# A change to a kernel

A Trainium2 kernel in raw Bass. Each change is traced through the code before it is run; then its result is given, and at the end why.

## The inputs

From the reference program:

~~~python
kernel_name = 'mk_decoder_postln_d1_seqx_r4_ed4d60'
~~~

The reference program's inputs, by name, type and shape:

~~~text
x: float32 [4, 512, 256]
ctx_1024: float32 [4, 512, 256]
L0_attn_Wq: float32 [256, 256]
L0_attn_Wk: float32 [256, 256]
L0_attn_Wv: float32 [256, 256]
L0_attn_Wo: float32 [256, 256]
L0_attn_gamma: float32 [16]
L0_ffn_weight: float32 [256, 256]
L0_ffn_bias: float32 [256]
~~~

## The kernel

This version passes the check below. Parts that the changes do not touch are left out, as marked.

~~~python
import concourse.bass as bass
from concourse import mybir
from contextlib import ExitStack
F32, F32R, BF16, I16 = mybir.dt.float32, mybir.dt.float32r, mybir.dt.bfloat16, mybir.dt.int16
ALU = mybir.AluOpType
ACT = mybir.ActivationFunctionType
AX = mybir.AxisListType
B, S, E, H = 4, 512, 256, 16
D = E // H
P = 128
T = S // P
C = E // P
HC = H // C
SCALE = D ** -0.5
EPS = 1e-5
FP8_MAX = 448.0
Q_PIECE = (0, 0, 0, 1, 1, 2)
K_PIECE = (0, 1, 2, 0, 1, 0)
BLOCKS = len(Q_PIECE)
NORM = BLOCKS * D
ONES = NORM + 6
WAYS = 2
SCORES = 3 * H // WAYS
SLOTS = 8
GROUP = 4
PACK = 1280
KEY_AT = {3: 0, 2: 512, 0: 896, 1: 1024}
CTX_AT = {0: 0, 1: 512, 3: 896, 2: 1024}
TWO_ONES = 1.0 + 0x3F80 * 2.0 ** -23
def past(n):
    return n + 1
def head(n):
    g, q = n // GROUP, n % GROUP
    return HC * (g // 2) + 2 * q + g % 2
def decoder_layer(nc, x, ctx_in, Wq, Wk, Wv, Wo, gamma, weight, bias, out):
    es = ExitStack()
    with es:
        def sb(name, shape, dt=F32):
            return es.enter_context(nc.sbuf_tensor(name, shape, dt))
        def ps(name, shape):
            return es.enter_context(nc.psum_tensor(name, shape, F32))
        def sem(name):
            return es.enter_context(nc.semaphore(name))
        x_rows = x.rearrange("b (t p) e -> p (b t) e", p=P)
        ctx_rows = ctx_in.rearrange("b (t p) e -> p (b t) e", p=P)
        out_rows = out.rearrange("b (t p) e -> p (b t) e", p=P)
        piece_dram = nc.dram_tensor("piece_dram", [B * 2 * C, P, 3, S], BF16).ap()
        norm_dram = nc.dram_tensor("norm_dram", [B * 2, H, 3, S], BF16).ap()
        w_low = {n: sb(n + "_low", [P, C, E], F32R) for n in ("wq", "wk", "wv")}
        wo_sb = sb("wo_sb", [P, C, E])
        ident = sb("ident", [P, P])
# ... lines 52 to 63 left out
        xT_low = sb("xT_low", [P, C, S], F32R)
        w_high = {n: sb(n + "_high", [P, C, E], F32R) for n in ("wq", "wk", "wv")}
        cT = sb("cT", [P, C, S])
        piece = sb("piece", [P, 4, 3, S], BF16)
        rest = sb("rest", [P, 4, S])
        square = sb("square", [P, 4, S])
        n_piece = sb("n_piece", [P, 3, S], BF16)
        n_rest = sb("n_rest", [P, S])
        q_stack = sb("q_stack", [P, H, S], BF16)
        k_stack = sb("k_stack", [P, H, S], BF16)
        v_sb = sb("v_sb", [P, T, H, 2 * D])
        e_sb = sb("e_sb", [P, SLOTS, PACK])
        gram = sb("gram", [P, PACK])
# ... lines 77 to 95 left out
        s_ps = [ps(f"s_ps{i}", [P, 2 * S]) for i in range(WAYS)]
        z_ps = ps("z_ps", [P, S])
        o_ps = ps("o_ps", [P, S])
# ... lines 99 to 107 left out
        piece_st = [sem(f"piece_st{u}") for u in range(4)]
        norm_st = sem("norm_st")
        stack_ld = [sem(f"stack_ld{c}") for c in range(C)]
        norm_ld = [sem(f"norm_ld{c}") for c in range(C)]
        out_st = sem("out_st")
        ones_set = sem("ones_set")
        k_ones_set = sem("k_ones_set")
        const_pool = sem("const_pool")
# ... lines 116 to 121 left out
        cT_mm = sem("cT_mm")
        gram_mm = sem("gram_mm")
        qk_mm = sem("qk_mm")
        exp_free = sem("exp_free")
        wo_mm = sem("wo_mm")
        xat_mm = sem("xat_mm")
        x2T_mm = sem("x2T_mm")
        wT_mm = sem("wT_mm")
        ffn_mm = sem("ffn_mm")
        xT_act = sem("xT_act")
        piece1 = sem("piece1")
        squared = sem("squared")
        piece2 = sem("piece2")
        norm1 = sem("norm1")
        norm2 = sem("norm2")
        exp_done = sem("exp_done")
        oT_act = sem("oT_act")
        cT_act = sem("cT_act")
# ... lines 140 to 145 left out
        w_tops = sem("w_tops")
        w_parts = sem("w_parts")
        rest_dve = sem("rest_dve")
        piece3 = sem("piece3")
        norm_rest = sem("norm_rest")
        norm3 = sem("norm3")
        clamped = sem("clamped")
        cT_dve = sem("cT_dve")
        added = sem("added")
# ... lines 155 to 185 left out
        def _(sp):
# ... lines 187 to 193 left out
            def cell_of(pb, u):
                return bass.ds(4 * pb + 2 * (u % 2) + u // 2, 1)
            def store(pb, u):
                sp.wait_ge(piece2, 4 * pb + u + 1)
                sp.wait_ge(piece3, 4 * pb + u + 1)
                sp.dma_start(piece_dram[cell_of(pb, u)].rearrange("a p i s -> p (a i) s"), piece[:, u]).then_inc(piece_st[u], 16)
            def load(pb, u, first):
                side, c = u % 2, u // 2
                if u == 0:
                    sp.wait_ge(ones_set, 1)
                    sp.wait_ge(k_ones_set, 1)
                if not first:
                    sp.wait_ge(qk_mm, SCORES * (pb - 1) + SCORES // 2 * (c + 1))
                sp.wait_ge(piece_st[u], 16 * (pb + 1))
                stack, pieces = ((q_stack, Q_PIECE), (k_stack, K_PIECE))[side]
                src = piece_dram[cell_of(pb, u)].rearrange("a (h d) i s -> i d (a h) s", d=D)
                for r, i in enumerate(pieces):
                    sp.dma_start(stack[r * D:(r + 1) * D, c * HC:(c + 1) * HC, :], src[i]).then_inc(stack_ld[c], 16)
            def norms_out(pb):
                sp.wait_ge(norm2, pb + 1)
                sp.wait_ge(norm3, pb + 1)
                cell = bass.ds(2 * pb, 2)
                for c in range(C):
                    for side in range(2):
                        at = 64 * c + 32 * side
                        sp.dma_start(norm_dram[cell].rearrange("(w a) h i s -> w h (a i) s", w=2)[side, c * HC:(c + 1) * HC],
                                     n_piece[at:at + HC]).then_inc(norm_st, 16)
            def norms_back(pb, c):
                sp.wait_ge(norm_st, 64 * (pb + 1))
                src = norm_dram[bass.ds(2 * pb, 2)].rearrange("(w a) h i s -> w i (a h) s", w=2)
                for side, stack in enumerate((q_stack, k_stack)):
                    sp.dma_start(stack[NORM + 3 * side:NORM + 3 * side + 3, c * HC:(c + 1) * HC, :],
                                 src[side, :, c * HC:(c + 1) * HC]).then_inc(norm_ld[c], 16)
            def residual(b):
                sp.wait_ge(added, past(4 * b))
                sp.dma_start(x_res[:], x_rows[:, bass.ds(T * b, T), :]).then_inc(x_res_ld, 16)
            def rows_in(n):
                sp.wait_ge(xT_mm, 2 * n + 2)
                sp.dma_start(x_in[:], x_rows[:, bass.ds(T * (n + 1), T), :]).then_inc(x_in_ld, 16)
            def context_in(n):
                sp.wait_ge(cT_mm, 2 * n)
                sp.dma_start(c_in[:], ctx_rows[:, bass.ds(T * n, T), :]).then_inc(c_in_ld, 16)
# ... lines 236 to 266 left out
        def _(pe):
            mm, tr = nc.tensor.matmul, nc.tensor.transpose
            def x_transposed(pb, c, close):
                pe.wait_ge(x_in_ld, 16 * (pb + 1))
                if close:
                    pe.wait_ge(added, past(4 * (pb - 2) + c + 1))
                elif pb == 1:
                    pe.wait_ge(gram_act, 3 - c)
                for t in range(T):
                    last = tr(m_ps[c][:, t * P:(t + 1) * P], x_in[:, t, c * P:(c + 1) * P], ident[:])
                last.then_inc(xT_mm, 1)
            def project(pb, u, bank, close):
                side, c = u % 2, u // 2
                if u == 0:
                    pe.wait_ge(x_parts, 2 * pb + 2)
                elif bank is m_ps[1] and u == 2:
                    if close:
                        pe.wait_ge(added, past(4 * (pb - 2) + 4))
                    else:
                        pe.wait_ge(squared, 4 * pb + 2)
                        pe.wait_ge(rest_dve, 4 * pb + 2)
                elif bank is m_ps[0] and u == 3:
                    if close:
                        pe.wait_ge(x2T_act, past(pb - 1))
                    else:
                        pe.wait_ge(squared, 4 * pb + 1)
                        pe.wait_ge(rest_dve, 4 * pb + 1)
                name = ("wq", "wk")[side]
                n = 0
                for k in range(C):
                    for w, a in ((w_high[name], xT_high), (w_high[name], xT_low), (w_low[name], xT_high)):
                        last = mm(bank[:, 0:S], w[:, k, c * P:(c + 1) * P], a[:, k, :],
                                  start=(n == 0), stop=(n == 3 * C - 1))
                        n += 1
                last.then_inc(proj_mm, 1)
            def norms(pb, close, bank=m_ps[1]):
                pe.wait_ge(squared, 4 * pb + 4)
                pe.wait_ge(rest_dve, 4 * pb + 4)
                if close:
                    pe.wait_ge(x2T_dve, past(pb - 1))
                for c in range(C):
                    for side in range(2):
                        at = 64 * c + 32 * side
                        last = mm(bank[at:at + 32, :], norm_w[:, c, :], square[:, 2 * c + side, :], start=True, stop=True)
                last.then_inc(norm_mm, 1)
            def values(pb, n, first=False):
                if n == 0 and not first:
                    pe.wait_ge(norm_rest, pb + 1)
                    pe.wait_ge(gram_act, 3 * pb)
                for t in (2 * n, 2 * n + 1):
                    i = 0
                    for k in range(C):
                        for a, w in ((xT_high, w_high["wv"]), (xT_high, w_low["wv"]), (xT_low, w_high["wv"])):
                            last = mm(m_ps[n][:, (t % 2) * E:(t % 2 + 1) * E], a[:, k, t * P:(t + 1) * P],
                                      w[:, k, :], start=(i == 0), stop=(i == 3 * C - 1))
                            i += 1
                last.then_inc(v_mm, 1)
            def ctx_transposed(n, c, prep, first=False):
                pe.wait_ge(c_in_ld, 16 * (n + 1))
                if first:
                    pe.wait_ge(v_act, c + 1)
                elif not prep:
                    pe.wait_ge((x2T_act, x2T_dve)[c], past(n))
                elif c == 0:
                    pe.wait_ge(squared, 4 * n + 8)
                    pe.wait_ge(rest_dve, 4 * n + 8)
                else:
                    pe.wait_ge(norm_rest, n + 2)
                for t in range(T):
                    last = tr(m_ps[c][:, t * P:(t + 1) * P], c_in[:, t, c * P:(c + 1) * P], ident[:])
                last.then_inc(cT_mm, 1)
            def context_gram(n, i):
                if i == 0:
                    pe.wait_ge(cT_act, n + 1)
                    pe.wait_ge(cT_dve, n + 1)
                if i == 2:
                    pe.wait_ge(gram_act, 3 * n + 1)
                for j in ((0,), (1, 3), (2,))[i]:
                    w, at = S - P * j, CTX_AT[j] - i * S
                    for k in range(C):
                        last = mm(m_ps[i % 2][:, at:at + w], cT[:, k, j * P:(j + 1) * P],
                                  cT[:, k, j * P:S], start=(k == 0), stop=(k == C - 1))
                last.then_inc(gram_mm, 1)
            def distances(b, p, parts=(0, 1, 2), first=False):
                if p in (0, HC // 2) and 0 in parts:
                    c = p // (HC // 2)
                    pe.wait_ge(norm_ld[c], 32 * (b + 1))
                    pe.wait_ge(stack_ld[c], 32 * BLOCKS * (b + 1))
                for i in parts:
                    if not (first and p == 0):
                        pe.wait_ge(exp_done, SCORES * b + 3 * (p - 1) + i + 1)
                    for h, j in ((i, 3), (i, 2), (i, 0)) if i < 2 else ((0, 1), (1, 1)):
                        w, n = P * (j + 1), head(2 * p + h)
                        dst = s_ps[h][:, KEY_AT[j]:KEY_AT[j] + w] if i < 2 else z_ps[:, h * w:(h + 1) * w]
                        last = mm(dst, k_stack[:, n, j * P:(j + 1) * P], q_stack[:, n, 0:w], start=True, stop=True)
                    last.then_inc(qk_mm, 1)
            def attend(b, g, js=(3, 2, 1, 0)):
                if js[0] == 3:
                    pe.wait_ge(masked, H * b + GROUP * (g + 1))
                    if g == 0:
                        pe.wait_ge(v_act, 2 * b + 2)
                        pe.wait_ge(oT_act, past(2 * b))
                    if g == 2:
                        pe.wait_ge(oT_act, past(2 * b + 1))
                for j in js:
                    w = P * (j + 1)
                    for q in range(GROUP):
                        slot = (GROUP * g + q) % SLOTS
                        last = mm(o_ps[32 * q:32 * q + 32, 0:w], v_sb[:, j, head(GROUP * g + q), :], e_sb[:, slot, KEY_AT[j]:KEY_AT[j] + w],
                                  start=(g % 2 == 0 and j == 3), stop=(g % 2 == 1 and j == 0))
                if js[-1] == 0:
                    last.then_inc(exp_free, 1)
            def project_out(b, p, scores):
                if scores:
                    pe.wait_ge(v_act, 2 * b + 3 + p)
                else:
                    pe.wait_ge(gram_act, 3 * b + 3)
                pe.wait_ge(oT_act, past(2 * b + 2))
                for t in (2 * p, 2 * p + 1):
                    for c in range(C):
                        last = mm(m_ps[p][:, (t % 2) * E:(t % 2 + 1) * E], oT[:, c, t * P:(t + 1) * P],
                                  wo_sb[:, c, :], start=(c == 0), stop=(c == C - 1))
                last.then_inc(wo_mm, 1)
            def attend_context(b, p, prep):
                if p == 0:
                    pe.wait_ge(gram_masked, b + 1)
                if prep:
                    pe.wait_ge(squared, 4 * b + 9 + p)
                    pe.wait_ge(rest_dve, 4 * b + 9 + p)
                for t in (2 * p, 2 * p + 1):
                    pe.wait_ge(normed, 8 * b + t + 1)
                    for j in range(t + 1):
                        at = CTX_AT[j] + P * (t - j)
                        last = mm(m_ps[p][:, (t % 2) * E:(t % 2 + 1) * E], gram[:, at:at + P], x1[:, j, :],
                                  start=(j == 0), stop=(j == t))
                last.then_inc(xat_mm, 1)
            def x2_transposed(b, c, prep):
                if prep and c == 1:
                    pe.wait_ge(squared, 4 * b + 11)
                    pe.wait_ge(rest_dve, 4 * b + 11)
                pe.wait_ge(normed, 8 * b + 8)
                for t in range(T):
                    last = tr(m_ps[c][:, t * P:(t + 1) * P], x2[:, t, c * P:(c + 1) * P], ident[:])
                last.then_inc(x2T_mm, 1)
            def period(n, close, scores, prep):
# ... lines 412 to 416 left out
                if close:
                    project_out(n - 1, 0, scores)
                if scores:
                    distances(n, 2, (0,))
                if close:
                    project_out(n - 1, 1, scores)
                if scores:
                    distances(n, 2, (1, 2))
                    distances(n, 3, (0,))
                    attend(n, 0, (3,))
                if prep:
                    x_transposed(n + 1, 0, True)
                if scores:
                    distances(n, 3, (1,))
                if prep:
                    x_transposed(n + 1, 1, True)
                if scores:
                    attend(n, 0, (2, 1, 0))
                    distances(n, 3, (2,))
                if prep:
                    project(n + 1, 0, m_ps[0], True)
                    project(n + 1, 1, m_ps[1], True)
                if scores:
                    distances(n, 4, (0, 1))
                if close:
                    attend_context(n - 1, 0, prep)
                    attend_context(n - 1, 1, prep)
                if scores:
                    distances(n, 4, (2,))
                    distances(n, 5, (0, 1))
                    attend(n, 1, (3, 2))
                    distances(n, 5, (2,))
                if prep:
                    project(n + 1, 2, m_ps[1], True)
                if scores:
                    attend(n, 1, (1, 0))
                if close:
                    x2_transposed(n - 1, 0, prep)
                if scores:
                    distances(n, 6, (0,))
                if prep:
                    project(n + 1, 3, m_ps[0], True)
                if close:
                    x2_transposed(n - 1, 1, prep)
                if scores:
                    distances(n, 6, (1, 2))
                    distances(n, 7, (0,))
                if prep:
                    norms(n + 1, True)
                if scores:
                    ctx_transposed(n, 0, prep)
                    distances(n, 7, (1, 2))
                    attend(n, 2, (3,))
                    ctx_transposed(n, 1, prep)
                    attend(n, 2, (2, 1, 0))
# ... lines 472 to 499 left out
            last.then_inc(wT_mm, 1)
            project(1, 0, m_ps[0], False)
            project(1, 1, m_ps[1], False)
            distances(0, 0, (0, 1), first=True)
            pe.wait_ge(wT_dve, 1)
            distances(0, 0, (2,), first=True)
            distances(0, 1)
            distances(0, 2, (0, 1))
            project(1, 2, m_ps[1], False)
            distances(0, 2, (2,))
            distances(0, 3, (0,))
            project(1, 3, m_ps[0], False)
            distances(0, 3, (1, 2))
            distances(0, 4, (0,))
            attend(0, 0)
            distances(0, 4, (1,))
            norms(1, False)
            distances(0, 4, (2,))
            distances(0, 5, (0, 1))
            attend(0, 1, (3, 2))
            distances(0, 5, (2,))
            attend(0, 1, (1, 0))
            distances(0, 6)
            distances(0, 7)
            attend(0, 2)
# ... lines 525 to 547 left out
        def _(act):
            act_fn = nc.scalar.activation
            def x_transposed(pb, c):
                act.wait_ge(xT_mm, 2 * pb + c + 1)
                act.wait_ge(v_mm, 2 * pb)
                act_fn(xT_high[:, c, :], m_ps[c][:], ACT.Copy).then_inc(xT_act, 1)
# ... lines 554 to 557 left out
            def w_top(name, loaded, n):
                act.wait_ge(loaded, n)
                act_fn(w_high[name][:], w_raw[name], ACT.Copy).then_inc(w_tops, 1)
            def pieces(pb, u, bank):
                act.wait_ge(proj_mm, 4 * pb + u + 1)
                act.wait_ge(piece_st[u], 16 * pb)
                if u % 2 == 0:
                    act_fn(piece[:, u, 0, :], bank[:, 0:S], ACT.Copy, scale=q_scale[:, u // 2:u // 2 + 1]).then_inc(piece1, 1)
                else:
                    act_fn(piece[:, u, 0, :], bank[:, 0:S], ACT.Copy).then_inc(piece1, 1)
                act.wait_ge(norm_mm, pb)
                act_fn(square[:, u, :], bank[:, 0:S], ACT.Square).then_inc(squared, 1)
            def piece_2(pb, u):
                act.wait_ge(rest_dve, 4 * pb + u + 1)
                act_fn(piece[:, u, 1, :], rest[:, u, :], ACT.Copy).then_inc(piece2, 1)
            def norm_1(pb, bank=m_ps[1]):
                act.wait_ge(norm_mm, pb + 1)
                act.wait_ge(norm_st, 64 * pb)
                act_fn(n_piece[:, 0, :], bank[:], ACT.Copy).then_inc(norm1, 1)
            def norm_2(pb):
                act.wait_ge(norm_rest, pb + 1)
                act_fn(n_piece[:, 1, :], n_rest[:], ACT.Copy).then_inc(norm2, 1)
            def exps(b, p, parts=(0, 1, 2)):
                slot = 2 * p % SLOTS
                for i in parts:
                    act.wait_ge(qk_mm, SCORES * b + 3 * p + i + 1)
                    if p % 2 == 0 and i == 0:
                        act.wait_ge(exp_free, 4 * b + p // 2 + 1)
                    if i < 2:
                        act_fn(e_sb[:, slot + i, 0:2 * S], s_ps[i][:], ACT.Exp).then_inc(exp_done, 1)
                    else:
                        act_fn(e_sb[:, slot:slot + 2, 2 * S:PACK], z_ps[:].rearrange("p (h s) -> p h s", h=2),
                               ACT.Exp).then_inc(exp_done, 1)
            def heads_out(b, c):
                act.wait_ge(exp_free, 4 * b + 2 * c + 4)
                act.wait_ge(wo_mm, past(2 * b))
                act_fn(oT[:, c, :], o_ps[:], ACT.Copy).then_inc(oT_act, 1)
            def ctx_transposed(pb):
                act.wait_ge(cT_mm, 2 * pb + 1)
                act.wait_ge(gram_mm, 3 * pb)
                act_fn(cT[:, 0, :], m_ps[0][:], ACT.Copy).then_inc(cT_act, 1)
            def context_gram(pb, n):
                if n == 0:
                    act.wait_ge(xat_mm, past(2 * pb))
                act.wait_ge(gram_mm, 3 * pb + n + 1)
                a, z = n * S, min(n * S + S, PACK)
                act_fn(gram[:, a:z], m_ps[n % 2][:, 0:z - a], ACT.Copy).then_inc(gram_act, 1)
            def values(pb, n):
                act.wait_ge(exp_free, 4 * pb + 2)
                act.wait_ge(v_mm, 2 * pb + n + 1)
                for t in range(2):
                    dst = v_sb[:, 2 * n + t].rearrange("p (a r) (z d) -> p a r z d", r=2, z=2)
                    s = m_ps[n][:, t * E:(t + 1) * E].rearrange("p (a r d) -> p a r d", r=2, d=D)
                    for r in range(2):
                        last = act_fn(dst[:, :, r, r, :], s[:, :, r, :], ACT.Copy)
                last.then_inc(v_act, 1)
            def x2_transposed(b):
                act.wait_ge(x2T_mm, 2 * b + 1)
                act_fn(x2T[:, 0, bass.ds(S * b, S)], m_ps[0][:], ACT.Copy).then_inc(x2T_act, 1)
            def period(n, close, scores, prep):
# ... lines 618 to 632 left out
                if scores:
                    exps(n, 3, (2,))
                    exps(n, 4)
                if prep:
                    piece_2(n + 1, 0)
                    piece_2(n + 1, 1)
                if scores:
                    exps(n, 5)
                if prep:
# ... lines 642 to 650 left out
                    heads_out(n, 0)
                if prep:
                    norm_1(n + 1)
                    piece_2(n + 1, 2)
                    piece_2(n + 1, 3)
                    norm_2(n + 1)
                if scores:
                    ctx_transposed(n)
                    exps(n, 7)
# ... lines 660 to 669 left out
            pieces(0, 0, first_bank[0])
            pieces(0, 1, first_bank[1])
            pieces(0, 2, first_bank[2])
            piece_2(0, 0)
            piece_2(0, 1)
            pieces(0, 3, first_bank[3])
            act.wait_ge(const_pool, 3)
            values(0, 0)
            values(0, 1)
            piece_2(0, 2)
            ctx_transposed(0)
            piece_2(0, 3)
            norm_1(0, o_ps)
            context_gram(0, 0)
            norm_2(0)
            context_gram(0, 1)
            context_gram(0, 2)
            x_transposed(1, 0)
            x_transposed(1, 1)
            pieces(1, 0, m_ps[0])
            pieces(1, 1, m_ps[1])
            piece_2(1, 0)
            exps(0, 0)
            exps(0, 1)
            exps(0, 2)
            pieces(1, 2, m_ps[1])
            exps(0, 3)
            pieces(1, 3, m_ps[0])
            piece_2(1, 1)
            piece_2(1, 2)
            piece_2(1, 3)
            exps(0, 4, (0, 1))
            norm_1(1)
            exps(0, 4, (2,))
            exps(0, 5, (0, 1))
            norm_2(1)
            exps(0, 5, (2,))
            exps(0, 6)
            exps(0, 7)
# ... lines 709 to 718 left out
            def near(b):
                act_fn(x2_near[:, b], x2T[:, :, b * S:(b + 1) * S], ACT.Copy, scale=fin[:, 2:3]).then_inc(scaled, 1)
            def rows_in_scale(b):
                rows = x2b[:, T * b:T * (b + 1), :]
                act_fn(rows, rows, ACT.Copy, scale=fin[:, 5:6]).then_inc(rows_scaled, 1)
# ... lines 724 to 742 left out
        def _(dve):
            done = [0]
            def link(ins):
                done[0] += 1
                ins.then_inc(step, 1)
                dve.wait_ge(step, done[0])
            def x_split(pb, c):
                dve.wait_ge(xT_act, 2 * pb + c + 1)
                nc.vector.tensor_tensor(xT_low[:, c, :], m_ps[c][:], xT_high[:, c, :].bitcast(F32), ALU.subtract).then_inc(x_parts, 1)
            def w_rest(name, n):
                dve.wait_ge(w_tops, n)
                nc.vector.tensor_tensor(w_low[name][:], w_raw[name], w_high[name][:].bitcast(F32), ALU.subtract).then_inc(w_parts, 1)
            def rests(pb, u, bank):
                dve.wait_ge(piece1, 4 * pb + u + 1)
                dve.wait_ge(piece2, 4 * pb)
                scale = q_scale[:, u // 2:u // 2 + 1] if u % 2 == 0 else 1.0
                dve.wait_ge(squared, 4 * pb + u + 1)
                nc.vector.scalar_tensor_tensor(rest[:, u, :], bank[:, 0:S], scale, piece[:, u, 0, :],
                                               ALU.mult, ALU.subtract).then_inc(rest_dve, 1)
            def piece_3(pb, u):
                dve.wait_ge(piece2, 4 * pb + u + 1)
                nc.vector.tensor_tensor(piece[:, u, 2, :], rest[:, u, :], piece[:, u, 1, :], ALU.subtract).then_inc(piece3, 1)
            def norm_rests(pb, bank=m_ps[1]):
                dve.wait_ge(norm1, pb + 1)
                nc.vector.tensor_tensor(n_rest[:], bank[:], n_piece[:, 0, :], ALU.subtract).then_inc(norm_rest, 1)
            def norm_3(pb):
                dve.wait_ge(norm2, pb + 1)
                nc.vector.tensor_tensor(n_piece[:, 2, :], n_rest[:], n_piece[:, 1, :], ALU.subtract).then_inc(norm3, 1)
            def clamp(b, h):
                dve.wait_ge(exp_done, SCORES * b + 3 * (h // 2) + 3)
                e = e_sb[:, h % SLOTS, :]
                nc.vector.tensor_scalar(e, e, clamp_hi[:, head(h):head(h) + 1], clamp_lo[:, head(h):head(h) + 1],
                                        ALU.min, ALU.max).then_inc(clamped, 1)
            def ctx_transposed(pb):
                dve.wait_ge(cT_mm, 2 * pb + 2)
                dve.wait_ge(gram_mm, 3 * pb)
                nc.vector.tensor_copy(cT[:, 1, :], m_ps[1][:]).then_inc(cT_dve, 1)
# ... lines 780 to 792 left out
            def ln_var(p):
                nc.vector.tensor_scalar(var_eps[:, 2 * p:2 * p + 2], mean_var[:, 2 * p:2 * p + 2, 1], EPS, None,
                                        ALU.add).then_inc(var_ready, 1)
# ... lines 796 to 812 left out
            def ln_out(b, n, p):
                dst = (x1, x2)[n]
                if n == 0:
                    dve.wait_ge(xat_mm, past(2 * b))
                else:
                    dve.wait_ge(biased, past(b))
                dve.wait_ge(rstd_ready, 4 * b + 2 * n + p + 1)
                for t in range(2 * p, 2 * p + 2):
                    nc.vector.tensor_scalar(dst[:, t, :], y[:, t, :], mean_var[:, t, 0:1], rstd[:, t:t + 1],
                                            ALU.subtract, ALU.mult).then_inc(normed, 1)
            def x2_transposed(b):
                dve.wait_ge(x2T_mm, 2 * b + 2)
                nc.vector.tensor_copy(x2T[:, 1, bass.ds(S * b, S)], m_ps[1][:]).then_inc(x2T_dve, 1)
            def largest(b):
                dve.wait_ge(normed, 8 * b + 8)
                nc.vector.tensor_reduce(amax[:, bass.ds(b, 1)], x2[:], AX.XY, ALU.max,
                                        apply_absolute_value=True).then_inc(amax_dve, 1)
            def period(n, close, scores, prep):
# ... lines 831 to 859 left out
                if close:
                    ln_out(n - 1, 1, 0)
                    ln_out(n - 1, 1, 1)
                if prep:
                    piece_3(n + 1, 0)
                    piece_3(n + 1, 1)
                if scores:
                    clamp(n, 9)
                if prep:
# ... lines 869 to 879 left out
                    norm_rests(n + 1)
                if scores:
                    clamp(n, 12)
                if prep:
                    norm_3(n + 1)
                if scores:
                    ctx_transposed(n)
                    clamp(n, 13)
                if prep:
                    piece_3(n + 1, 2)
                if scores:
                    clamp(n, 14)
                    clamp(n, 15)
                if close:
                    largest(n - 1)
                if prep:
                    piece_3(n + 1, 3)
            def quantise(src, scale, near, tmp, t):
                link(nc.vector.tensor_scalar(tmp.bitcast(I16), near.bitcast(I16), 0x7F80, None, ALU.bitwise_and))
                link(nc.vector.tensor_scalar(tmp, tmp, 2.0 ** -6, 1.5 * 2.0 ** 20, ALU.max, ALU.mult))
                for c in range(C):
                    last = nc.vector.scalar_tensor_tensor(t[:, c], src[:, c], scale, tmp[:, c], ALU.mult, ALU.add)
                return last
# ... lines 903 to 914 left out
            def weight_transposed():
                dve.wait_ge(wT_mm, 1)
                nc.vector.tensor_copy(wT.rearrange("p c e -> p (c e)"), z_ps[:]).then_inc(wT_dve, 1)
            def weight_largest():
                dve.wait_ge(ffn_in, 32)
                nc.vector.tensor_reduce(amax[:, B:B + 1], wn, AX.XY, ALU.max, apply_absolute_value=True).then_inc(amax_dve, 1)
# ... lines 921 to 940 left out
            rests(0, 1, first_bank[1])
            rests(0, 2, first_bank[2])
            weight_largest()
            piece_3(0, 0)
            piece_3(0, 1)
            rests(0, 3, first_bank[3])
            ctx_transposed(0)
            piece_3(0, 2)
            norm_rests(0, o_ps)
            norm_3(0)
            piece_3(0, 3)
            x_split(1, 0)
            x_split(1, 1)
            weight_transposed()
# ... lines 955 to 964 left out
            rests(1, 3, m_ps[0])
            clamp(0, 6)
            clamp(0, 7)
            piece_3(1, 0)
            piece_3(1, 1)
            piece_3(1, 2)
            norm_rests(1)
            clamp(0, 8)
            piece_3(1, 3)
            clamp(0, 9)
            clamp(0, 10)
            norm_3(1)
            clamp(0, 11)
            clamp(0, 12)
            clamp(0, 13)
# ... lines 980 to 990 left out
            def quantised(b):
                dve.wait_ge(scaled, b + 1)
                quantise(x2T[:, :, b * S:(b + 1) * S], fin[:, 2:3], x2_near[:, b], magic[:, b], total[:, b]).then_inc(quant_parts, 1)
# ... lines 994 to 1022 left out
            PAIRS = B * T // 2
# ... lines 1024 to 1033 left out
        def _(pool):
# ... lines 1035 to 1097 left out
                            pattern=[[D, 32]], channel_multiplier=-1).then_inc(const_pool, 1)
            g.memset(v_sb[:], 0.0).then_inc(const_pool, 1)
            pool.wait_ge(const_pool, 3)
            g.memset(q_stack[NORM:P].bitcast(F32), TWO_ONES).then_inc(ones_set, 1)
            pool.wait_ge(ones_set, 1)
            g.memset(k_stack[NORM:P].bitcast(F32), 0.0).then_inc(const_pool, 1)
            pool.wait_ge(const_pool, 4)
            g.memset(k_stack[NORM:ONES].bitcast(F32), TWO_ONES).then_inc(k_ones_set, 1)
            pool.wait_ge(k_ones_set, 1)
            g.memset(neg_half[:], -0.5).then_inc(exp_free, 2)
            pool.wait_ge(amax_dve, 1)
            g.partition_all_reduce(fin[:, 1:2], amax[:, B:B + 1], P, bass.bass_isa.ReduceOp.max).then_inc(amax_all, 1)
# ... lines 1110 to 1139 left out
_INS = ["x", "ctx_1024", "L0_attn_Wq", "L0_attn_Wk", "L0_attn_Wv", "L0_attn_Wo", "L0_attn_gamma", "L0_ffn_weight",
        "L0_ffn_bias"]
def kernel(**inputs):
# ... lines 1143 to 1147 left out
    for name in _INS:
        a = _np.ascontiguousarray(inputs[name])
        arrays[f"in_{name}"] = a
        args.append(nc.dram_tensor(f"in_{name}", a.shape, mybir.dt.from_np(a.dtype), kind="ExternalInput").ap())
    out = nc.dram_tensor("out_x", (B, S, E), F32, kind="ExternalOutput").ap()
# ... lines 1153 to 1156 left out
~~~

## The check

Each version is built for the chip and then run in the instruction-level simulator with its race detector on. The run must end, and the outputs must be finite and agree with the reference within bounds. A version can fail by a data race, a semaphore race, a deadlock, NaN or inf, wrong values, a read of memory that it has not written, or a refusal by the build. The simulator fills memory that was never written with NaN and refuses most reads of bytes that still belong to an earlier tile.

## Change 1, to the kernel above

~~~diff
--- before.py
+++ after.py
@@ -14,11 +14,13 @@
 SCALE = D ** -0.5
 EPS = 1e-5
 FP8_MAX = 448.0
-Q_PIECE = (0, 0, 0, 1, 1, 2)
-K_PIECE = (0, 1, 2, 0, 1, 0)
+Q_PIECE = (0, 1, 0)
+K_PIECE = (0, 0, 1)
 BLOCKS = len(Q_PIECE)
 NORM = BLOCKS * D
-ONES = NORM + 6
+ROWS = NORM + 4
+HALF = P // 2
+QUAD = HC // 2
 WAYS = 2
 SCORES = 3 * H // WAYS
 SLOTS = 8
@@ -26,12 +28,16 @@
 PACK = 1280
 KEY_AT = {3: 0, 2: 512, 0: 896, 1: 1024}
 CTX_AT = {0: 0, 1: 512, 3: 896, 2: 1024}
-TWO_ONES = 1.0 + 0x3F80 * 2.0 ** -23
 def past(n):
     return n + 1
+def column(n):
+    return 2 * (n % 2) + n % GROUP // 2
+def stacked(n):
+    g = n // GROUP
+    return QUAD * (g // 2) + 2 * (n % GROUP // 2) + g % 2
 def head(n):
-    g, q = n // GROUP, n % GROUP
-    return HC * (g // 2) + 2 * q + g % 2
+    g = n // GROUP
+    return HC * (g // 2) + 2 * column(n) + g % 2
 def decoder_layer(nc, x, ctx_in, Wq, Wk, Wv, Wo, gamma, weight, bias, out):
     es = ExitStack()
     with es:
@@ -44,8 +50,8 @@
         x_rows = x.rearrange("b (t p) e -> p (b t) e", p=P)
         ctx_rows = ctx_in.rearrange("b (t p) e -> p (b t) e", p=P)
         out_rows = out.rearrange("b (t p) e -> p (b t) e", p=P)
-        piece_dram = nc.dram_tensor("piece_dram", [B * 2 * C, P, 3, S], BF16).ap()
-        norm_dram = nc.dram_tensor("norm_dram", [B * 2, H, 3, S], BF16).ap()
+        piece_dram = nc.dram_tensor("piece_dram", [B * 2 * C, P, 2, S], F32).ap()
+        norm_dram = nc.dram_tensor("norm_dram", [B * 2, H, 2, S], F32).ap()
         w_low = {n: sb(n + "_low", [P, C, E], F32R) for n in ("wq", "wk", "wv")}
         wo_sb = sb("wo_sb", [P, C, E])
         ident = sb("ident", [P, P])
@@ -64,13 +70,11 @@
         xT_low = sb("xT_low", [P, C, S], F32R)
         w_high = {n: sb(n + "_high", [P, C, E], F32R) for n in ("wq", "wk", "wv")}
         cT = sb("cT", [P, C, S])
-        piece = sb("piece", [P, 4, 3, S], BF16)
-        rest = sb("rest", [P, 4, S])
+        piece = sb("piece", [P, 4, 2, S], F32R)
         square = sb("square", [P, 4, S])
-        n_piece = sb("n_piece", [P, 3, S], BF16)
-        n_rest = sb("n_rest", [P, S])
-        q_stack = sb("q_stack", [P, H, S], BF16)
-        k_stack = sb("k_stack", [P, H, S], BF16)
+        n_piece = sb("n_piece", [P, 2, S], F32R)
+        q_stack = sb("q_stack", [P, H // 2, S], F32R)
+        k_stack = sb("k_stack", [P, H // 2, S], F32R)
         v_sb = sb("v_sb", [P, T, H, 2 * D])
         e_sb = sb("e_sb", [P, SLOTS, PACK])
         gram = sb("gram", [P, PACK])
@@ -131,9 +135,7 @@
         xT_act = sem("xT_act")
         piece1 = sem("piece1")
         squared = sem("squared")
-        piece2 = sem("piece2")
         norm1 = sem("norm1")
-        norm2 = sem("norm2")
         exp_done = sem("exp_done")
         oT_act = sem("oT_act")
         cT_act = sem("cT_act")
@@ -146,9 +148,7 @@
         w_tops = sem("w_tops")
         w_parts = sem("w_parts")
         rest_dve = sem("rest_dve")
-        piece3 = sem("piece3")
         norm_rest = sem("norm_rest")
-        norm3 = sem("norm3")
         clamped = sem("clamped")
         cT_dve = sem("cT_dve")
         added = sem("added")
@@ -194,9 +194,10 @@
             def cell_of(pb, u):
                 return bass.ds(4 * pb + 2 * (u % 2) + u // 2, 1)
             def store(pb, u):
-                sp.wait_ge(piece2, 4 * pb + u + 1)
-                sp.wait_ge(piece3, 4 * pb + u + 1)
-                sp.dma_start(piece_dram[cell_of(pb, u)].rearrange("a p i s -> p (a i) s"), piece[:, u]).then_inc(piece_st[u], 16)
+                sp.wait_ge(piece1, 4 * pb + u + 1)
+                sp.wait_ge(rest_dve, 4 * pb + u + 1)
+                sp.dma_start(piece_dram[cell_of(pb, u)].rearrange("a p i s -> p (a i) s"),
+                             piece[:, u].bitcast(F32)).then_inc(piece_st[u], 16)
             def load(pb, u, first):
                 side, c = u % 2, u // 2
                 if u == 0:
@@ -206,24 +207,27 @@
                     sp.wait_ge(qk_mm, SCORES * (pb - 1) + SCORES // 2 * (c + 1))
                 sp.wait_ge(piece_st[u], 16 * (pb + 1))
                 stack, pieces = ((q_stack, Q_PIECE), (k_stack, K_PIECE))[side]
-                src = piece_dram[cell_of(pb, u)].rearrange("a (h d) i s -> i d (a h) s", d=D)
+                src = piece_dram[cell_of(pb, u)].rearrange("a (z h d) i s -> z i d (a h) s", z=2, d=D)
                 for r, i in enumerate(pieces):
-                    sp.dma_start(stack[r * D:(r + 1) * D, c * HC:(c + 1) * HC, :], src[i]).then_inc(stack_ld[c], 16)
+                    for z in range(2):
+                        at = HALF * z + r * D
+                        sp.dma_start(stack[at:at + D, c * QUAD:(c + 1) * QUAD, :].bitcast(F32), src[z, i]).then_inc(stack_ld[c], 16)
             def norms_out(pb):
-                sp.wait_ge(norm2, pb + 1)
-                sp.wait_ge(norm3, pb + 1)
+                sp.wait_ge(norm1, pb + 1)
+                sp.wait_ge(norm_rest, pb + 1)
                 cell = bass.ds(2 * pb, 2)
                 for c in range(C):
                     for side in range(2):
                         at = 64 * c + 32 * side
                         sp.dma_start(norm_dram[cell].rearrange("(w a) h i s -> w h (a i) s", w=2)[side, c * HC:(c + 1) * HC],
-                                     n_piece[at:at + HC]).then_inc(norm_st, 16)
+                                     n_piece[at:at + HC].bitcast(F32)).then_inc(norm_st, 16)
             def norms_back(pb, c):
                 sp.wait_ge(norm_st, 64 * (pb + 1))
-                src = norm_dram[bass.ds(2 * pb, 2)].rearrange("(w a) h i s -> w i (a h) s", w=2)
+                src = norm_dram[bass.ds(2 * pb, 2)].rearrange("(w a) (c z h) i s -> w c z i (a h) s", w=2, c=C, z=2)
                 for side, stack in enumerate((q_stack, k_stack)):
-                    sp.dma_start(stack[NORM + 3 * side:NORM + 3 * side + 3, c * HC:(c + 1) * HC, :],
-                                 src[side, :, c * HC:(c + 1) * HC]).then_inc(norm_ld[c], 16)
+                    for z in range(2):
+                        at = HALF * z + NORM + 2 * side
+                        sp.dma_start(stack[at:at + 2, c * QUAD:(c + 1) * QUAD, :].bitcast(F32), src[side, c, z]).then_inc(norm_ld[c], 16)
             def residual(b):
                 sp.wait_ge(added, past(4 * b))
                 sp.dma_start(x_res[:], x_rows[:, bass.ds(T * b, T), :]).then_inc(x_res_ld, 16)
@@ -347,19 +351,20 @@
                         last = mm(m_ps[i % 2][:, at:at + w], cT[:, k, j * P:(j + 1) * P],
                                   cT[:, k, j * P:S], start=(k == 0), stop=(k == C - 1))
                 last.then_inc(gram_mm, 1)
-            def distances(b, p, parts=(0, 1, 2), first=False):
-                if p in (0, HC // 2) and 0 in parts:
+            def distances(b, p, first=False):
+                if p in (0, HC // 2):
                     c = p // (HC // 2)
-                    pe.wait_ge(norm_ld[c], 32 * (b + 1))
-                    pe.wait_ge(stack_ld[c], 32 * BLOCKS * (b + 1))
-                for i in parts:
-                    if not (first and p == 0):
-                        pe.wait_ge(exp_done, SCORES * b + 3 * (p - 1) + i + 1)
-                    for h, j in ((i, 3), (i, 2), (i, 0)) if i < 2 else ((0, 1), (1, 1)):
-                        w, n = P * (j + 1), head(2 * p + h)
-                        dst = s_ps[h][:, KEY_AT[j]:KEY_AT[j] + w] if i < 2 else z_ps[:, h * w:(h + 1) * w]
-                        last = mm(dst, k_stack[:, n, j * P:(j + 1) * P], q_stack[:, n, 0:w], start=True, stop=True)
-                    last.then_inc(qk_mm, 1)
+                    pe.wait_ge(norm_ld[c], 64 * (b + 1))
+                    pe.wait_ge(stack_ld[c], 64 * BLOCKS * (b + 1))
+                if not (first and p == 0):
+                    pe.wait_ge(exp_done, SCORES * b + 3 * p)
+                for h, j in ((1, 1), (0, 3), (1, 3), (0, 2), (1, 2), (0, 0), (1, 0), (0, 1)):
+                    w, n = P * (j + 1), stacked(2 * p + h)
+                    dst = z_ps[:, h * w:(h + 1) * w] if j == 1 else s_ps[h][:, KEY_AT[j]:KEY_AT[j] + w]
+                    rows = slice(HALF * h, HALF * h + ROWS)
+                    m = mm(dst, k_stack[rows, n, j * P:(j + 1) * P], q_stack[rows, n, 0:w], start=True, stop=True)
+                    if (h, j) in ((0, 0), (1, 0), (0, 1)):
+                        m.then_inc(qk_mm, 1)
             def attend(b, g, js=(3, 2, 1, 0)):
                 if js[0] == 3:
                     pe.wait_ge(masked, H * b + GROUP * (g + 1))
@@ -370,9 +375,9 @@
                         pe.wait_ge(oT_act, past(2 * b + 1))
                 for j in js:
                     w = P * (j + 1)
-                    for q in range(GROUP):
-                        slot = (GROUP * g + q) % SLOTS
-                        last = mm(o_ps[32 * q:32 * q + 32, 0:w], v_sb[:, j, head(GROUP * g + q), :], e_sb[:, slot, KEY_AT[j]:KEY_AT[j] + w],
+                    for n in range(GROUP * g, GROUP * g + GROUP):
+                        slot, q = n % SLOTS, column(n)
+                        last = mm(o_ps[32 * q:32 * q + 32, 0:w], v_sb[:, j, head(n), :], e_sb[:, slot, KEY_AT[j]:KEY_AT[j] + w],
                                   start=(g % 2 == 0 and j == 3), stop=(g % 2 == 1 and j == 0))
                 if js[-1] == 0:
                     last.then_inc(exp_free, 1)
@@ -417,35 +422,28 @@
                 if close:
                     project_out(n - 1, 0, scores)
                 if scores:
-                    distances(n, 2, (0,))
+                    distances(n, 2)
                 if close:
                     project_out(n - 1, 1, scores)
                 if scores:
-                    distances(n, 2, (1, 2))
-                    distances(n, 3, (0,))
+                    distances(n, 3)
                     attend(n, 0, (3,))
                 if prep:
                     x_transposed(n + 1, 0, True)
-                if scores:
-                    distances(n, 3, (1,))
-                if prep:
                     x_transposed(n + 1, 1, True)
                 if scores:
                     attend(n, 0, (2, 1, 0))
-                    distances(n, 3, (2,))
                 if prep:
                     project(n + 1, 0, m_ps[0], True)
                     project(n + 1, 1, m_ps[1], True)
                 if scores:
-                    distances(n, 4, (0, 1))
+                    distances(n, 4)
                 if close:
                     attend_context(n - 1, 0, prep)
                     attend_context(n - 1, 1, prep)
                 if scores:
-                    distances(n, 4, (2,))
-                    distances(n, 5, (0, 1))
+                    distances(n, 5)
                     attend(n, 1, (3, 2))
-                    distances(n, 5, (2,))
                 if prep:
                     project(n + 1, 2, m_ps[1], True)
                 if scores:
@@ -453,19 +451,17 @@
                 if close:
                     x2_transposed(n - 1, 0, prep)
                 if scores:
-                    distances(n, 6, (0,))
+                    distances(n, 6)
                 if prep:
                     project(n + 1, 3, m_ps[0], True)
                 if close:
                     x2_transposed(n - 1, 1, prep)
                 if scores:
-                    distances(n, 6, (1, 2))
-                    distances(n, 7, (0,))
+                    distances(n, 7)
                 if prep:
                     norms(n + 1, True)
                 if scores:
                     ctx_transposed(n, 0, prep)
-                    distances(n, 7, (1, 2))
                     attend(n, 2, (3,))
                     ctx_transposed(n, 1, prep)
                     attend(n, 2, (2, 1, 0))
@@ -500,25 +496,18 @@
             last.then_inc(wT_mm, 1)
             project(1, 0, m_ps[0], False)
             project(1, 1, m_ps[1], False)
-            distances(0, 0, (0, 1), first=True)
             pe.wait_ge(wT_dve, 1)
-            distances(0, 0, (2,), first=True)
+            distances(0, 0, first=True)
             distances(0, 1)
-            distances(0, 2, (0, 1))
+            distances(0, 2)
             project(1, 2, m_ps[1], False)
-            distances(0, 2, (2,))
-            distances(0, 3, (0,))
+            distances(0, 3)
             project(1, 3, m_ps[0], False)
-            distances(0, 3, (1, 2))
-            distances(0, 4, (0,))
             attend(0, 0)
-            distances(0, 4, (1,))
+            distances(0, 4)
             norms(1, False)
-            distances(0, 4, (2,))
-            distances(0, 5, (0, 1))
-            attend(0, 1, (3, 2))
-            distances(0, 5, (2,))
-            attend(0, 1, (1, 0))
+            distances(0, 5)
+            attend(0, 1)
             distances(0, 6)
             distances(0, 7)
             attend(0, 2)
@@ -567,16 +556,10 @@
                     act_fn(piece[:, u, 0, :], bank[:, 0:S], ACT.Copy).then_inc(piece1, 1)
                 act.wait_ge(norm_mm, pb)
                 act_fn(square[:, u, :], bank[:, 0:S], ACT.Square).then_inc(squared, 1)
-            def piece_2(pb, u):
-                act.wait_ge(rest_dve, 4 * pb + u + 1)
-                act_fn(piece[:, u, 1, :], rest[:, u, :], ACT.Copy).then_inc(piece2, 1)
             def norm_1(pb, bank=m_ps[1]):
                 act.wait_ge(norm_mm, pb + 1)
                 act.wait_ge(norm_st, 64 * pb)
                 act_fn(n_piece[:, 0, :], bank[:], ACT.Copy).then_inc(norm1, 1)
-            def norm_2(pb):
-                act.wait_ge(norm_rest, pb + 1)
-                act_fn(n_piece[:, 1, :], n_rest[:], ACT.Copy).then_inc(norm2, 1)
             def exps(b, p, parts=(0, 1, 2)):
                 slot = 2 * p % SLOTS
                 for i in parts:
@@ -633,9 +616,6 @@
                 if scores:
                     exps(n, 3, (2,))
                     exps(n, 4)
-                if prep:
-                    piece_2(n + 1, 0)
-                    piece_2(n + 1, 1)
                 if scores:
                     exps(n, 5)
                 if prep:
@@ -651,9 +631,6 @@
                     heads_out(n, 0)
                 if prep:
                     norm_1(n + 1)
-                    piece_2(n + 1, 2)
-                    piece_2(n + 1, 3)
-                    norm_2(n + 1)
                 if scores:
                     ctx_transposed(n)
                     exps(n, 7)
@@ -670,39 +647,29 @@
             pieces(0, 0, first_bank[0])
             pieces(0, 1, first_bank[1])
             pieces(0, 2, first_bank[2])
-            piece_2(0, 0)
-            piece_2(0, 1)
             pieces(0, 3, first_bank[3])
             act.wait_ge(const_pool, 3)
             values(0, 0)
             values(0, 1)
-            piece_2(0, 2)
             ctx_transposed(0)
-            piece_2(0, 3)
             norm_1(0, o_ps)
             context_gram(0, 0)
-            norm_2(0)
             context_gram(0, 1)
             context_gram(0, 2)
             x_transposed(1, 0)
             x_transposed(1, 1)
             pieces(1, 0, m_ps[0])
             pieces(1, 1, m_ps[1])
-            piece_2(1, 0)
             exps(0, 0)
             exps(0, 1)
             exps(0, 2)
             pieces(1, 2, m_ps[1])
             exps(0, 3)
             pieces(1, 3, m_ps[0])
-            piece_2(1, 1)
-            piece_2(1, 2)
-            piece_2(1, 3)
             exps(0, 4, (0, 1))
             norm_1(1)
             exps(0, 4, (2,))
             exps(0, 5, (0, 1))
-            norm_2(1)
             exps(0, 5, (2,))
             exps(0, 6)
             exps(0, 7)
@@ -754,20 +721,13 @@
                 nc.vector.tensor_tensor(w_low[name][:], w_raw[name], w_high[name][:].bitcast(F32), ALU.subtract).then_inc(w_parts, 1)
             def rests(pb, u, bank):
                 dve.wait_ge(piece1, 4 * pb + u + 1)
-                dve.wait_ge(piece2, 4 * pb)
                 scale = q_scale[:, u // 2:u // 2 + 1] if u % 2 == 0 else 1.0
                 dve.wait_ge(squared, 4 * pb + u + 1)
-                nc.vector.scalar_tensor_tensor(rest[:, u, :], bank[:, 0:S], scale, piece[:, u, 0, :],
+                nc.vector.scalar_tensor_tensor(piece[:, u, 1, :], bank[:, 0:S], scale, piece[:, u, 0, :].bitcast(F32),
                                                ALU.mult, ALU.subtract).then_inc(rest_dve, 1)
-            def piece_3(pb, u):
-                dve.wait_ge(piece2, 4 * pb + u + 1)
-                nc.vector.tensor_tensor(piece[:, u, 2, :], rest[:, u, :], piece[:, u, 1, :], ALU.subtract).then_inc(piece3, 1)
             def norm_rests(pb, bank=m_ps[1]):
                 dve.wait_ge(norm1, pb + 1)
-                nc.vector.tensor_tensor(n_rest[:], bank[:], n_piece[:, 0, :], ALU.subtract).then_inc(norm_rest, 1)
-            def norm_3(pb):
-                dve.wait_ge(norm2, pb + 1)
-                nc.vector.tensor_tensor(n_piece[:, 2, :], n_rest[:], n_piece[:, 1, :], ALU.subtract).then_inc(norm3, 1)
+                nc.vector.tensor_tensor(n_piece[:, 1, :], bank[:], n_piece[:, 0, :].bitcast(F32), ALU.subtract).then_inc(norm_rest, 1)
             def clamp(b, h):
                 dve.wait_ge(exp_done, SCORES * b + 3 * (h // 2) + 3)
                 e = e_sb[:, h % SLOTS, :]
@@ -860,9 +820,6 @@
                 if close:
                     ln_out(n - 1, 1, 0)
                     ln_out(n - 1, 1, 1)
-                if prep:
-                    piece_3(n + 1, 0)
-                    piece_3(n + 1, 1)
                 if scores:
                     clamp(n, 9)
                 if prep:
@@ -880,20 +837,14 @@
                     norm_rests(n + 1)
                 if scores:
                     clamp(n, 12)
-                if prep:
-                    norm_3(n + 1)
                 if scores:
                     ctx_transposed(n)
                     clamp(n, 13)
-                if prep:
-                    piece_3(n + 1, 2)
                 if scores:
                     clamp(n, 14)
                     clamp(n, 15)
                 if close:
                     largest(n - 1)
-                if prep:
-                    piece_3(n + 1, 3)
             def quantise(src, scale, near, tmp, t):
                 link(nc.vector.tensor_scalar(tmp.bitcast(I16), near.bitcast(I16), 0x7F80, None, ALU.bitwise_and))
                 link(nc.vector.tensor_scalar(tmp, tmp, 2.0 ** -6, 1.5 * 2.0 ** 20, ALU.max, ALU.mult))
@@ -941,14 +892,9 @@
             rests(0, 1, first_bank[1])
             rests(0, 2, first_bank[2])
             weight_largest()
-            piece_3(0, 0)
-            piece_3(0, 1)
             rests(0, 3, first_bank[3])
             ctx_transposed(0)
-            piece_3(0, 2)
             norm_rests(0, o_ps)
-            norm_3(0)
-            piece_3(0, 3)
             x_split(1, 0)
             x_split(1, 1)
             weight_transposed()
@@ -965,15 +911,10 @@
             rests(1, 3, m_ps[0])
             clamp(0, 6)
             clamp(0, 7)
-            piece_3(1, 0)
-            piece_3(1, 1)
-            piece_3(1, 2)
             norm_rests(1)
             clamp(0, 8)
-            piece_3(1, 3)
             clamp(0, 9)
             clamp(0, 10)
-            norm_3(1)
             clamp(0, 11)
             clamp(0, 12)
             clamp(0, 13)
@@ -1098,12 +1039,8 @@
                             pattern=[[D, 32]], channel_multiplier=-1).then_inc(const_pool, 1)
             g.memset(v_sb[:], 0.0).then_inc(const_pool, 1)
             pool.wait_ge(const_pool, 3)
-            g.memset(q_stack[NORM:P].bitcast(F32), TWO_ONES).then_inc(ones_set, 1)
-            pool.wait_ge(ones_set, 1)
-            g.memset(k_stack[NORM:P].bitcast(F32), 0.0).then_inc(const_pool, 1)
-            pool.wait_ge(const_pool, 4)
-            g.memset(k_stack[NORM:ONES].bitcast(F32), TWO_ONES).then_inc(k_ones_set, 1)
-            pool.wait_ge(k_ones_set, 1)
+            g.memset(q_stack[:].bitcast(F32), 1.0).then_inc(ones_set, 1)
+            g.memset(k_stack[:].bitcast(F32), 1.0).then_inc(k_ones_set, 1)
             g.memset(neg_half[:], -0.5).then_inc(exp_free, 2)
             pool.wait_ge(amax_dve, 1)
             g.partition_all_reduce(fin[:, 1:2], amax[:, B:B + 1], P, bass.bass_isa.ReduceOp.max).then_inc(amax_all, 1)
~~~

### Trace

1. Hunks in order.
 - Constants: Q_PIECE/K_PIECE go from 6 to 3 entries, NORM=48, ROWS=52, HALF=64, QUAD=4. `column` and `stacked` are new, and `head` is re-permuted.
 - DRAM: piece_dram and norm_dram become F32 with 2 pieces.
 - SBUF: piece, n_piece, q_stack and k_stack become F32R; `rest` and `n_rest` go.
 - Semaphores piece2, norm2, piece3 and norm3 go.
 - SP: store, load, norms_out and norms_back get new waits and a z half.
 - PE: `distances` works on row halves and loses `parts`; `attend` uses column(n); the schedules merge.
 - ACT: piece_2 and norm_2 go.
 - DVE: rests and norm_rests write the low piece directly; piece_3 and norm_3 go.
 - Pool: both stacks are memset whole to 1.0, and the const_pool 4 step goes.

2. Head maps. For n=0..3, `column` gives 0,2,1,3, so `head` gives 0,4,2,6 and `stacked` gives 0,0,2,2. For n=4..7 heads are 1,5,3,7 and stacked 1,1,3,3. For n=8, head 8 and stacked 4; for n=15, g=3, column 3, head 15, stacked 7. The load splits `(z h d)` with z=2, so head 4 of chunk 0 is z=1, h=0: rows 64 up, slot 0. `distances` reads n=1 with h=1 at `HALF * h`, slot 0. For n=15: head 15 is chunk 1, z=1, h=3, slot 4+3=7. All agree.

3. Does `attend` still put heads in the right o_ps rows? n=1 (head 4) goes to partition 32*2=64, which is 16*4. n=5 (head 5) goes to the same quadrant, using the odd half of v_sb's 32 columns. The g even, j=3 matmul covers w=512 in each quadrant first with start. clamp indexes `clamp_hi[:, head(h):...]`, using the same map. The context result is consistent.

4. Contraction rows. Pieces pair as q0k0, q1k0, q0k1 in rows 0-47. Rows 48-49 hold q's norm against ones in k_stack; rows 50-51 hold ones in q_stack against k's norm. The ones come from `g.memset(q_stack[:].bitcast(F32), 1.0)` and its k twin, which also cover rows 112-115 of the upper half. Rows 52-63 are not read, since `slice(HALF * h, HALF * h + ROWS)` ends at 52 or 116. The dropped low-by-low product matches the three-product scheme that `project` already uses.

5. The memsets now overlap rows that loads write. Could a load beat them? `load` with u=0 waits ones_set 1 and k_ones_set 1. The order of SP calls is in left-out lines; with u=0 first, one queue holds the later DMAs behind those waits. The `neg_half` memset no longer follows a k_ones_set wait, but it touches its own buffer; exps p=0 waits exp_free 1, so no attend increment can precede its +2.

6. DMA counts. stack_ld[c]: 2 sides x 3 pieces x 2 halves x 16 = 192 = `64 * BLOCKS`. norm_ld[c]: 2 x 2 x 16 = 64, as waited. norm_st: 4 x 16 = 64, unchanged. Shapes: src[z,i] is [16,4,512] into stack [16,4,512]; norms src[side,c,z] is [2,4,512] into two rows. The merged axis `a` has size one, as in the old `(a i)`. Every DMA side is bitcast to F32. The Trainium skill's DMA page says a float32r destination always casts, and casting is SWDGE only, so the bitcasts keep these SP DMAs plain.

7. Removed waits: who now protects piece[:, u, 1] from store(pb-1,u) still reading? rests waits `piece1, 4 * pb + u + 1`, and ACT raises that only after `piece_st[u], 16 * pb`. For n_piece[:,1], norm_rests waits norm1, which follows `norm_st, 64 * pb`. The store waits piece1 and rest_dve, hence both halves. norms_out waits norm1 and norm_rest likewise. Each pair closes by chaining.

8. First use of the score banks. The banks in `first_bank` are not printed. distances(0,0) waits norm_ld[0], hence norms_out, hence the batch's norms, which wait squared 4 and rest_dve 4. rests also waits squared, so all readers of the first projections are done. z_ps holds the transposed weight; `pe.wait_ge(wT_dve, 1)` now precedes the whole of distances(0,0), whose first matmul writes z_ps.

9. Two row tiles, one bank. h=0 uses array rows from 0 and h=1 from 64. s_ps[0] and s_ps[1] are separate two-bank tensors, each written by one half. z_ps is one bank: (1,1) writes columns 256-511 and (0,1) writes 0-255. The Trainium skill's PSUM page says different row tiles may not write one bank at once. The order is (1,1),(0,3),(1,3),(0,2),(1,2),(0,0),(1,0),(0,1). The TensorE page has matmuls complete in program order, so (0,3) finishes no earlier than (1,1); (0,2), (0,0) and (0,1) use the same row tile as (0,3) and queue behind it. Thus (0,1) is three matmuls of its tile past the overlap.
   The next pair's (1,1) waits exp_done 3p, which includes the z_ps read, so it cannot overlap (0,1) either. start=True on both clears only bits, and nothing accumulates there.

10. Score counts. Increments come at (0,0), (1,0), (0,1): +1, +2, +3. exps part 0 needs s_ps[0], finished by (0,0); part 1 needs s_ps[1], finished by (1,0); part 2 needs both z halves, finished by (0,1). Eight pairs give 24 = SCORES, and load's 12(c+1) falls after p=3 and p=7.

11. `distances` now waits for every part of the previous exps: does that close a cycle? Batch 0: distances 3 waits 9, where ACT runs exps 0-2 with exp_free at 2. project(1,2) precedes distances 3, so pieces(1,2) before exps 3 is fed; project(1,3) feeds pieces(1,3) before exps 4. attend(0,0) raises exp_free to 3 for exps 4. ACT runs exps 4 parts 0-1, then norm_1(1), then part 2; PE issues norms(1) before distances 5, which waits 15. norms(1) needs rest_dve 8, and rests(1,3) needs only pieces(1,3). attend(0,1) brings exp_free to 4 for exps 6, before distances 7 waits 21. No cycle.

12. A steady period: distances 4 waits exps 3, after PE has issued both x_transposed and project 0 and 1. distances 5 waits exps 4, freed by attend(n,0). distances 7 waits exps 6 and now stands before norms(n+1); ACT's norm_1(n+1) comes after heads_out(n,0), with exps 7 still later. Part of ACT's `period` is left out, so exact positions of exps 2 and 6 cannot be read; nothing printed sets a needed exps behind a later PE instruction.

13. Legality. Matmul bases 0 and 64 with 52 rows start at allowed row positions, both operands alike; output is 128 partitions, up to 512 columns inside a bank (KEY_AT 512+384 and 896+128 end at 1024). DVE reads one PSUM tensor and one SBUF tensor in rests and norm_rests. Net SBUF use falls: piece +4096, rest -8192, n_piece +1024, n_rest -2048, stacks equal.

14. Forecast. The riskiest new access is the shared z_ps bank from two row tiles, closed by the order in `for h, j in ((1, 1), (0, 3), ...` and the exp_done wait. Remaining doubt lies in a build rule on F32R operands filled through F32 bitcasts, on which the Trainium skill does not say, and in the unprinted ACT order. A pass is expected.

Verdict before the run: it passes the check (chance of passing: 73 in 100).

### Result

The version failed with a data race.

~~~text
PsumBankConflict: PSUM bank conflict (core 0): PE WRITE(z_ps) and the earlier PE WRITE(z_ps) both use PSUM bank 4, partitions 0-31, and nothing orders them: the earlier instruction is PE instruction #101 and engine PE is only synchronized with PE instructions through #88. PSUM collision: two Tensor Engine matmuls from different row tiles (stationary operands at SBUF partitions 64 and 0, tiling mode 64x128) write the same PSUM bank quadrant (partitions 0-127 and 0-127) without ordering. The PE array runs different row tiles of one tiling mode concurrently; on trn2 this is NRT error 1004 (PSUM_COLLISION) at 4 or more fp32 columns per matmul and silently wrong sums at 1-2 columns.
Prior Instruction I-479 :  PE Matmult wait:S[stack_ld0]>=192 out=[dt.float32@z_ps_set+256:[[512, 128], [1, 256]]] in=[dt.float32r@q_stack_set+262144:[[4096, 52], [1, 256]], dt.float32r@k_stack_set+262272:[[4096, 52], [1, 128]]] start_tensor_calc=True stop_tensor_calc=True tile_size=(64, 128) tile_position=(64, 0) 
Current Instruction I-486 :  PE Matmult out=[dt.float32@z_ps_set:[[512, 128], [1, 256]]] in=[dt.float32r@q_stack_set:[[4096, 52], [1, 256]], dt.float32r@k_stack_set+128:[[4096, 52], [1, 128]]] start_tensor_calc=True stop_tensor_calc=True tile_size=(64, 128) tile_position=(0, 0)  update:S[qk_mm]++1
~~~

## Trying a fix

The message pairs two matmuls of distances(0, 0, first=True). I-479, PE #101, is (1, 1): stationary rows from 64, writing z_ps columns 256-511. I-486 is (0, 1): rows from 0, columns 0-255. Both write bank 4, yet PE is synchronized only through #88. The change's `rows = slice(HALF * h, HALF * h + ROWS)` put the heads in different row tiles, and its pair order leaves only program order between these writes; finishing in order does not prevent overlap. The repair can make (0, 1) wait on a completion at or after (1, 1). The matmul (1, 0) follows (1, 1) and raises qk_mm to SCORES * b + 3 * p + 2, so that count suffices without another semaphore. The next pair's (1, 1) already waits exp_done; each s_ps tensor uses one row tile.

~~~diff
--- before.py
+++ after.py
@@ -363,4 +363,6 @@
                     dst = z_ps[:, h * w:(h + 1) * w] if j == 1 else s_ps[h][:, KEY_AT[j]:KEY_AT[j] + w]
                     rows = slice(HALF * h, HALF * h + ROWS)
+                    if (h, j) == (0, 1):
+                        pe.wait_ge(qk_mm, SCORES * b + 3 * p + 2)
                     m = mm(dst, k_stack[rows, n, j * P:(j + 1) * P], q_stack[rows, n, 0:w], start=True, stop=True)
                     if (h, j) in ((0, 0), (1, 0), (0, 1)):
~~~

At pair p, the increments of (0, 0) and (1, 0) bring qk_mm from 3 * p to 3 * p + 2 within the batch. Both precede the wait, so it cannot deadlock, and the third increment comes after it. Completion of (1, 0) covers the earlier (1, 1). Counts and space stay unchanged. The early stop may have hidden a later race or wrong value, especially around left-out uses of the changed stacks; a pass is more likely. Chance of passing: 82 in 100.

The patched version passed the check.

The check found no further race and no hidden fault; the patched version was not run on a chip. The patch cures the fault but orders more than needed: only (1, 1) must finish before (0, 1), while the count also waits for (0, 0) and (1, 0). It gives up any overlap of (0, 1) with those two. The split into row halves stays.

## Why change 1 failed

The deciding rule is in the message and in the Trainium skill's PSUM page: different row tiles may not write one bank at the same time, and software must synchronise them. Disjoint columns do not help. Before the change, both operands covered all 128 partitions, so every score matmul used the whole array and queue order was enough.

Harm on a chip is unclear. The message names an error for such an overlap. The skill's TensorE page, however, has matmuls start and complete in program order, and six matmuls separate these two, so an overlap is not shown (not run).

The trace in hindsight. Step 9 went wrong. It found the very pair and quoted the row-tile rule, then closed it with "(0,2), (0,0) and (0,1) use the same row tile as (0,3) and queue behind it". That took queue order for synchronisation, although the waits printed in `distances` all preceded the eight matmuls. Its timing argument may hold on a chip, but the check asks for synchronisation.

Its exp_done argument for the next pair does rest on a wait, and is sound. Step 14 repeats the error by naming the order as half of what closes the access. The counts in steps 2, 6, 10 and 13 hold on recount.

To carry over. When a change splits matmul operands between row tiles, list each 32-partition quadrant of a PSUM bank that more than one row tile of one tiling mode writes, and look for a semaphore wait or an explicit drain between those writes; issue order on the Tensor Engine did not satisfy this check.
